# A change to a kernel

A Trainium2 kernel in Tile for eight cores. Each change is traced through the code before it is run; then its result is given, and at the end why.

## The inputs

From the reference program:

~~~python
kernel_name = 'mk_adj_preln_d2_adj_r2_608ef7'
_drawn_inputs = setup_float32
def setup_float32(seed: int=0):
    np.random.seed(seed)
    _w = jnp.asarray
    def _rec_inputs():
        import jax
        import jax.numpy as jnp
        _gk = jax.random.key(0)
        x = -0.0002928 + 1 * jax.random.normal(jax.random.fold_in(_gk, 1), (4096, 256), jnp.float32)
        _a = jax.random.bernoulli(jax.random.fold_in(_gk, 2), 0.000976562, (4096, 4096))
        _a = jnp.logical_or(_a, jnp.swapaxes(_a, -1, -2))
        _a = jnp.logical_or(_a, jnp.eye(4096, dtype=bool))
        _af = _a.astype(jnp.float32)
        adj = _af
        return (x, adj)
    x, adj = _rec_inputs()
    def _L0_gnn_setup():
        import jax, jax.numpy as jnp
        import numpy as np
        N = 4096
        D = 256
        L = 2
        NEG_SLOPE = 0.01
        def _gat_layer(x, W, adj):
            proj = x @ W
            Wh, Ws = jnp.split(proj, 2, axis=-1)
            scores = Wh @ Ws.T
            a = jax.nn.softmax(scores, axis=-1) * adj
            out = a @ Wh
            out = out + x
            return jax.nn.leaky_relu(out, NEG_SLOPE)
        key = jax.random.key(0)
        k1, k2, k3 = jax.random.split(key, 3)
        inputs = jax.random.normal(k1, (N, D), dtype=jnp.float32)
        adj = jax.random.randint(k2, (N, N), 0, 2).astype(jnp.float32)
        W_stack = jax.random.normal(k3, (L, D, 2 * D), dtype=jnp.float32) * (1.0 / np.sqrt(D))
        return {'inputs': inputs, 'adj': adj, 'W_stack': W_stack}
    _L0_gnn_all = _L0_gnn_setup()
    _L0_gnn_in = {k: v for k, v in _L0_gnn_all.items() if k in ('W_stack',)}
    del _L0_gnn_all
    def _L1_gnn_setup():
        import jax, jax.numpy as jnp
        import numpy as np
        N = 4096
        IN_C = 256
        OUT_C = 256
        key = jax.random.key(0)
        k1, k2, k3 = jax.random.split(key, 3)
        adj_matrix = jax.random.uniform(k1, (N, N), dtype=jnp.float32)
        x = jax.random.uniform(k2, (N, IN_C), dtype=jnp.float32)
        weight = jax.random.uniform(k3, (IN_C, OUT_C), dtype=jnp.float32) / 4 - 0.125
        return {'x': x, 'adj_matrix': adj_matrix, 'weight': weight}
    _L1_gnn_all = _L1_gnn_setup()
    _L1_gnn_in = {k: v for k, v in _L1_gnn_all.items() if k in ('weight',)}
    del _L1_gnn_all
    return {'x': x, 'adj': adj, 'L0_gnn_W_stack': _L0_gnn_in['W_stack'], 'L1_gnn_weight': _L1_gnn_in['weight']}
def setup_float32(seed=0):
    import zlib
    import numpy as np
    out = dict(_drawn_inputs(seed))
    spreads = {}
    factors = {'L0_gnn_W_stack': 3.848}
    for name, (base, spread) in spreads.items():
        noise = np.random.default_rng([zlib.crc32(name.encode()), seed]).standard_normal(out[name].shape)
        drawn = base * np.exp(spread * noise) if base else spread * noise
        out[name] = jnp.asarray(drawn.astype(out[name].dtype))
    for name, factor in factors.items():
        out[name] = (out[name] * factor).astype(out[name].dtype)
    return out
def setup_inputs():
    return {k: jnp.asarray(v).astype(jnp.bfloat16) for k, v in setup_float32(0).items()}
~~~

## The kernel

This version passes the check below.

~~~python
from contextlib import ExitStack
import concourse.bass as bass
import concourse.tile as tile
from concourse import mybir
BF = mybir.dt.bfloat16
HF = mybir.dt.float16
F32 = mybir.dt.float32
AF = mybir.ActivationFunctionType
ALU = mybir.AluOpType
AX = mybir.AxisListType
ET = mybir.EngineType
N, D, R, T = 4096, 256, 8, 4
P = 128
EPS = 1e-5
SLOPE = 0.01
def input_shard_spec():
    rows = (("core_a", "core_b", "hbm"), None)
    return {"x": rows, "adj": rows}
def kernel(tc, ins, outs):
    nc = tc.nc
    out = outs[0]
    with ExitStack() as es_:
        pool = lambda name, bufs: es_.enter_context(tc.sbuf_pool(name=name, bufs=bufs))
        pspool = lambda name, bufs: es_.enter_context(tc.psum_pool(name=name, bufs=bufs))
        const, keep, work, ework = pool("const", 1), pool("keep", 1), pool("work", 2), pool("ework", 3)
        adjp, small, snd_p, hTp = pool("adjp", 4), pool("small", 3), pool("snd_p", 4), pool("hTp", 4)
        ps_s, ps_t, ps_o = pspool("ps_s", 4), pspool("ps_t", 2), pspool("ps_o", 2)
        kv = [[keep.tile([P, R, 512], HF, name=f"kv{l}_{c}") for c in range(T)] for l in range(2)]
        gg = [keep.tile([P, R, D], HF, name=f"gg{c}") for c in range(T)]
        og = [kv[0][c][:, 0:4, :].rearrange("p a (b f) -> p (a b) f", b=2).bitcast(BF) for c in range(T)]
        cc = es_.enter_context(tc.collective(
            replica_groups=[list(range(R))], shared_outs=[a[:] for a in (*kv[0], *kv[1], *gg)], sems=16,
        ))
        es_.enter_context(tc.manual_schedule(engines={ET.PE, ET.DVE, ET.Activation, ET.Pool, ET.SP}))
        nc.scalar.preload_act_table_set("natural_log_exp_and_others")
        x0 = keep.tile([P, T, D], BF, name="x0")
        nc.sync.dma_start(out=x0[:], in_=ins["x"].rearrange("(t p) d -> p t d", p=P))
        wst = [const.tile([P, 2, 512], BF, name=f"wst{l}") for l in range(2)]
        wv = ins["L0_gnn_W_stack"].rearrange("l (k p) e -> l p k e", p=P)
        nc.sync.dma_start(out=wst[0][:], in_=wv[0])
        adj = [None] * T
        def load_adj(t, q=None, h=None):
            q = q or nc.gpsimd
            if h != 1:
                adj[t] = adjp.tile([P, N], BF, name="adj")
            src = ins["adj"][t * P:(t + 1) * P, :]
            if h is None:
                q.dma_start(out=adj[t][:], in_=src)
                return
            cut = lambda a: a.rearrange("p (r h f) -> p r h f", r=R, h=2)[:, :, h, :]
            q.dma_start(out=cut(adj[t][:]), in_=cut(src))
        load_adj(0, nc.sync)
        load_adj(1, nc.sync, 0)
        zw = const.tile([P, 512], BF, name="zw")
        nc.vector.memset(zw[:], 0.0)
        ident = const.tile([P, P], BF, name="ident")
        nc.gpsimd.memset(ident[:], 0.0)
        nc.gpsimd.affine_select(
            out=ident[:], in_=ident[:], compare_op=ALU.not_equal, fill=1.0, base=0,
            pattern=[[-1, P]], channel_multiplier=1,
        )
        identh = const.tile([P, P], HF, name="identh")
        nc.vector.tensor_copy(identh[:], ident[:])
        eps_t = const.tile([P, 1], F32, name="eps_t")
        nc.vector.memset(eps_t[:], EPS)
        warm = ps_o.tile([P, 512], F32, name="o")
        def keep_warm(k):
            for _ in range(k):
                nc.tensor.matmul(warm[:], zw[:, 0:P], zw[:], start=True, stop=True)
        keep_warm(9)
        at = [[keep.tile([P, R, P], BF, name=f"at{t}_{c}") for c in range(T)] for t in range(T)]
        resid = [[keep.tile([P, D], HF, name=f"res{t}") for t in range(T)]] * 2
        xr = [keep.tile([P, D], F32, name=f"xr{t}") for t in range(T)]
        qt = [[keep.tile([P, 2, P], HF, name=f"qt{t}") for t in range(T)]] * 2
        yown = [keep.tile([P, D], HF, name=f"yown{t}") for t in range(T)]
        dinv = keep.tile([P, T], F32, name="dinv")
        ldinv = keep.tile([P, T], F32, name="ldinv")
        deg = keep.tile([P, T], F32, name="deg")
        degh = keep.tile([P, T, 4], F32, name="degh")
        nc.vector.memset(degh[:], 0.0)
        def bcast(dst, src, sem):
            dst = dst if isinstance(dst, bass.AP) else dst[:]
            inc = cc.remote_dma_broadcast_einops(dst, src[:], remote_sem=cc.sems[sem], repeat="R p f -> S p R f")
            cc.wait_inc(cc.sems[sem], inc, acquire=[dst])
        def proj_a(l, t, early=False):
            tp = ps_s.tile([P, 2, P], HF, name="s") if early else ps_t.tile([P, 2, P], HF, name="tp")
            for k in range(2):
                nc.tensor.transpose(tp[:, k, :], resid[l][t][:, k * P:(k + 1) * P], identh[:])
            hT = hTp.tile([P, 2, P], HF, name="hT")
            nc.vector.tensor_copy(hT[:], tp[:])
            return hT
        def proj_b(l, t, hT, early=False):
            pj = ps_s.tile([P, 512], F32, name="s") if early else ps_t.tile([P, 512], F32, name="tp")
            for k in range(2):
                nc.tensor.matmul(pj[:, 0:D], hT[:, k, :], wst[l][:, k, 0:D], start=k == 0, stop=k == 1)
            for m in range(2):
                for k in range(2):
                    nc.tensor.matmul(
                        pj[:, D + m * P:D + (m + 1) * P], wst[l][:, k, D + m * P:D + (m + 1) * P], hT[:, k, :],
                        start=k == 0, stop=k == 1,
                    )
            snd = snd_p.tile([P, 512], HF, name="snd")
            nc.scalar.activation(out=snd[:], in_=pj[:], func=AF.Copy)
            bcast(kv[l][t], snd, l * T + t)
            return snd
        def proj_c(l, t, snd):
            tq = ps_t.tile([P, 2, P], HF, name="tp")
            for k in range(2):
                nc.tensor.transpose(tq[:, k, :], snd[:, k * P:(k + 1) * P], identh[:])
            nc.vector.tensor_copy(qt[l][t][:], tq[:])
        def adj_tr(t, c, dve=False):
            tp = ps_t.tile([P, R, P], BF, name="tp")
            for r in range(R):
                o = r * 512 + c * P
                nc.tensor.transpose(tp[:, r, :], adj[t][:, o:o + P], ident[:])
            if dve:
                nc.vector.tensor_copy(at[t][c][:], tp[:])
            else:
                nc.scalar.activation(out=at[t][c][:], in_=tp[:], func=AF.Copy)
        mv = small.tile([P, T, 2], F32, name="mv0")
        lv = small.tile([P, T], F32, name="lv0")
        sc = small.tile([P, T], F32, name="sc0")
        cent = [work.tile([P, D], F32, name="f32p" if t % 2 else "f32w") for t in range(T)]
        def ln_bn(t):
            bst = small.tile([P, 6], F32, name="ln_st")
            nc.vector.bn_stats(out=bst[:], in_=x0[:, t, :])
            nc.vector.bn_aggr(out=mv[:, t, :], in_=bst[:])
        def ln_rstd(a, b):
            nc.scalar.activation(out=lv[:, a:b], in_=mv[:, a:b, 1], func=AF.Ln, bias=eps_t[:])
            nc.scalar.activation(out=sc[:, a:b], in_=lv[:, a:b], func=AF.Exp, scale=-0.5)
        def ln_cent(t):
            nc.vector.tensor_scalar(
                out=cent[t][:], in0=x0[:, t, :], scalar1=mv[:, t, 0:1], scalar2=0.0, op0=ALU.subtract, op1=ALU.max
            )
        def ln_mul(t):
            nc.vector.tensor_scalar(out=resid[0][t][:], in0=cent[t][:], scalar1=sc[:, t:t + 1], scalar2=None, op0=ALU.mult)
        ln_bn(0)
        ln_rstd(0, 1)
        ln_cent(0)
        ln_bn(1)
        ln_mul(0)
        hT0 = proj_a(0, 0, True)
        ln_bn(2)
        ln_bn(3)
        ln_rstd(1, T)
        snds = [proj_b(0, 0, hT0, True)]
        keep_warm(7)
        for t in range(1, T):
            ln_cent(t)
        for t in range(1, T):
            ln_mul(t)
        hTs = [proj_a(0, t, True) for t in range(1, T)]
        proj_c(0, 0, snds[0])
        for t in range(1, T):
            snds.append(proj_b(0, t, hTs[t - 1], True))
            if t > 1:
                proj_c(0, t - 1, snds[t - 1])
        load_adj(1, h=1)
        load_adj(2)
        nc.gpsimd.dma_start(out=wst[1][:], in_=wv[1])
        wg = const.tile([P, 2, D], BF, name="wg")
        nc.gpsimd.dma_start(out=wg[:], in_=ins["L1_gnn_weight"].rearrange("(k p) e -> p k e", p=P))
        load_adj(3)
        adj_tr(0, 0)
        da = [keep.tile([P, D], F32, name=f"da{t}") for t in (1, 2)]
        djunk = const.tile([P, 1024], BF, name="djunk")
        djunk2 = const.tile([P, 1024], BF, name="djunk2")
        def degree_dve(t, h):
            nc.vector.tensor_scalar(
                out=djunk[:], in0=adj[t][:, h * 1024:(h + 1) * 1024], scalar1=1.0, scalar2=0.0,
                op0=ALU.mult, op1=ALU.add, accum_out=degh[:, t, h:h + 1],
            )
        def degree_act(t, h):
            nc.scalar.activation(
                out=djunk2[:], in_=adj[t][:, h * 1024:(h + 1) * 1024], func=AF.Copy, accum_out=degh[:, t, h:h + 1]
            )
        def degree_pool(t, b):
            a = da[t - 1]
            nc.gpsimd.tensor_tensor(
                out=a[:], in0=adj[t][:, 0:D] if b == 1 else a[:], in1=adj[t][:, b * D:(b + 1) * D], op=ALU.add
            )
        st = {}
        def s_stage(l, t, c):
            s = [ps_s.tile([P, 512], F32, name="s") for _ in range(2)]
            if (l, t) not in st:
                st[l, t] = dict(nm=small.tile([P, T], F32, name="nm"), ls=small.tile([P, 2 * T], F32, name="ls"), obs=[], n=0)
            d = st[l, t]
            i = d["n"]
            d["n"] += 1
            nm = d["nm"]
            hm = small.tile([P, 2], F32, name="hm")
            for h in range(2):
                for k in range(2):
                    nc.tensor.matmul(
                        s[h][:], qt[l][t][:, k, :],
                        kv[l][c][:, h * 4:(h + 1) * 4, D + k * P:D + (k + 1) * P], start=k == 0, stop=k == 1,
                    )
                nc.vector.reduce_max(hm[:, h:h + 1], s[h][:], axis=AX.X, negate=True)
            nc.vector.tensor_tensor(out=nm[:, i:i + 1], in0=hm[:, 0:1], in1=hm[:, 1:2], op=ALU.min)
            e = [ework.tile([P, 512], HF, name=f"e{h}") for h in range(2)]
            for h in range(2):
                nc.scalar.activation(
                    out=e[h][:], in_=s[h][:], func=AF.Exp, bias=nm[:, i:i + 1], accum_out=d["ls"][:, h * T + i:h * T + i + 1]
                )
            return e
        def t_stage(l, t, c, e):
            tp = ps_t.tile([P, R, P], HF, name="tp")
            for r in range(R):
                nc.tensor.transpose(tp[:, r, :], e[r // 4][:, (r % 4) * P:(r % 4 + 1) * P], identh[:])
            pt = ework.tile([P, R, P], HF, name="pt")
            nc.vector.tensor_tensor(out=pt[:], in0=tp[:], in1=at[t][c][:], op=ALU.mult)
            return pt
        def o_stage(l, t, c, pt):
            o = ps_o.tile([P, D], F32, name="o")
            for r in range(R):
                nc.tensor.matmul(o[:], pt[:, r, :], kv[l][c][:, r, 0:D], start=r == 0, stop=r == R - 1)
            obs = st[l, t]["obs"]
            if len(obs) < T - 1 or t < 2:
                ob = work.tile([P, D], F32, name=f"ob{len(obs)}")
                nc.scalar.activation(out=ob[:], in_=o[:], func=AF.Copy)
                obs.append(ob)
                return None
            return o
        def weights_a(l, t):
            d = st[l, t]
            d["nmin"] = small.tile([P, 1], F32, name="nmin")
            nc.vector.tensor_reduce(out=d["nmin"][:], in_=d["nm"][:], axis=AX.X, op=ALU.min)
            d["w"] = small.tile([P, 2, T], F32, name="w")
            for h in range(2):
                nc.scalar.activation(out=d["w"][:, h, :], in_=d["nm"][:], func=AF.Exp, scale=-1.0, bias=d["nmin"][:])
        def weights_b(l, t):
            d = st[l, t]
            junk = small.tile([P, 2 * T], F32, name="junk")
            lt = small.tile([P, 1], F32, name="lt")
            nc.vector.scalar_tensor_tensor(
                out=junk[:], in0=d["w"][:].rearrange("p h c -> p (h c)"), scalar=1.0, in1=d["ls"][:],
                op0=ALU.mult, op1=ALU.mult, accum_out=lt[:],
            )
            rl = small.tile([P, 1], F32, name="rl")
            nc.vector.reciprocal(rl[:], lt[:])
            wl = small.tile([P, T], F32, name="wl")
            nc.vector.tensor_scalar(out=wl[:], in0=d["w"][:, 0, :], scalar1=rl[:], scalar2=None, op0=ALU.mult)
            d["wl"] = wl
            d["acc"] = resid[l][t]
        def partial(l, t, i):
            d = st[l, t]
            na = hTp.tile([P, D], F32, name="acc")
            if t >= 2 and i == T - 2:
                nc.vector.scalar_tensor_tensor(
                    out=na[:], in0=d["obs"][i][:], scalar=d["wl"][:, i:i + 1], in1=d["acc"][:], op0=ALU.mult, op1=ALU.add
                )
            else:
                ob = d["obs"][i]
                nc.gpsimd.tensor_scalar(
                    out=ob[:], in0=ob[:], scalar1=d["wl"][:, i:i + 1], scalar2=0.0, op0=ALU.mult, op1=ALU.add
                )
                nc.gpsimd.tensor_tensor(out=na[:], in0=ob[:], in1=d["acc"][:], op=ALU.add)
            d["acc"] = na
        def finish(l, t, o):
            d = st[l, t]
            if o is None:
                pre = d["acc"]
            else:
                pre = work.tile([P, D], F32, name="f32p")
                nc.vector.scalar_tensor_tensor(
                    out=pre[:], in0=o[:], scalar=d["wl"][:, T - 1:T], in1=d["acc"][:], op0=ALU.mult, op1=ALU.add
                )
            if l == 0:
                nc.vector.scalar_tensor_tensor(out=resid[1][t][:], in0=pre[:], scalar=SLOPE, in1=pre[:], op0=ALU.mult, op1=ALU.max)
                return
            xo = work.tile([P, D], F32, name="f32w")
            if t >= 2:
                nc.vector.scalar_tensor_tensor(out=xo[:], in0=pre[:], scalar=SLOPE, in1=pre[:], op0=ALU.mult, op1=ALU.max)
                nc.vector.tensor_tensor(out=xr[t][:], in0=xo[:], in1=x0[:, t, :], op=ALU.add)
            else:
                nc.scalar.activation(out=xo[:], in_=pre[:], func=AF.Relu, scale=1.0 - SLOPE)
                nc.gpsimd.tensor_scalar(out=pre[:], in0=pre[:], scalar1=SLOPE, scalar2=0.0, op0=ALU.mult, op1=ALU.add)
                nc.gpsimd.tensor_tensor(out=pre[:], in0=pre[:], in1=x0[:, t, :], op=ALU.add)
                nc.gpsimd.tensor_tensor(out=xr[t][:], in0=xo[:], in1=pre[:], op=ALU.add)
        def finish_f(t):
            d = st[1, t]
            bst = small.tile([P, 6], F32, name="ln_st")
            nc.vector.bn_stats(out=bst[:], in_=xr[t][:])
            mv = small.tile([P, 2], F32, name="g_mv")
            nc.vector.bn_aggr(out=mv[:], in_=bst[:])
            lv = small.tile([P, 1], F32, name="g_lv")
            nc.scalar.activation(out=lv[:], in_=mv[:, 1:2], func=AF.Ln, bias=eps_t[:])
            sc = small.tile([P, 1], F32, name="g_sc")
            nc.scalar.activation(out=sc[:], in_=lv[:], func=AF.Exp, scale=-0.5, bias=ldinv[:, t:t + 1])
            d["g"] = (mv, sc)
        def finish_g(t):
            mv, sc = st[1, t]["g"]
            nb = small.tile([P, 1], F32, name="g_nb")
            nc.vector.scalar_tensor_tensor(out=nb[:], in0=mv[:, 0:1], scalar=-1.0, in1=sc[:], op0=ALU.mult, op1=ALU.mult)
            g = work.tile([P, D], HF, name="g")
            nc.scalar.activation(out=g[:], in_=xr[t][:], func=AF.Relu, scale=sc[:], bias=nb[:])
            return g
        def y_a(t, g):
            tp = ps_t.tile([P, 2, P], HF, name="tp")
            for k in range(2):
                nc.tensor.transpose(tp[:, k, :], g[:, k * P:(k + 1) * P], identh[:])
            gT = hTp.tile([P, 2, P], HF, name="hT")
            nc.vector.tensor_copy(gT[:], tp[:])
            return gT
        def y_b(t, gT):
            py = ps_t.tile([P, D], F32, name="tp")
            for k in range(2):
                nc.tensor.matmul(py[:], gT[:, k, :], wg[:, k, :], start=k == 0, stop=k == 1)
            nc.scalar.activation(out=yown[t][:], in_=py[:], func=AF.Copy)
            bcast(gg[t], yown[t], 8 + t)
        order = ((0, 0), (1, 0), (0, 1), (1, 1), (0, 2), (1, 2), (0, 3), (2, 0), (1, 3), (2, 1), (2, 2), (2, 3))
        items = [(l, *a) for l in range(2) for a in (*order, *((3, c) for c in range(T)))]
        last_of = {(l, t): max(n for n, i in enumerate(items) if i[:2] == (l, t)) for l in range(2) for t in range(T)}
        zt = [None] * T
        def z_own(t):
            zt[t] = ps_s.tile([P, D], F32, name="s")
            nc.tensor.matmul(zt[t][:], identh[:], yown[t][:], start=True, stop=False)
        def z_part(t, c):
            for r in range(R):
                nc.tensor.matmul(
                    zt[t][:], at[t][c][:, r, :], gg[c][:, r, :], start=False, stop=c == T - 1 and r == R - 1
                )
        def z_fin(t):
            rl = work.tile([P, D], F32, name="f32w")
            nc.scalar.activation(out=rl[:], in_=zt[t][:], func=AF.Relu, scale=dinv[:, t:t + 1])
            fo = work.tile([P, D], BF, name="fo")
            nc.vector.tensor_tensor(out=fo[:], in0=rl[:], in1=xr[t][:], op=ALU.add)
            bcast(og[t], fo, 12 + t)
            nc.sync.dma_start(out=out.rearrange("(r t p) d -> t p r d", r=R, t=T)[t], in_=og[t])
        dq = [(t, h) for t in range(1, T) for h in range(4)]
        aq = [(t, c) for t in range(2, T) for c in range(T)]
        NI = len(items)
        es, pts = {}, {}
        es[0] = s_stage(*items[0])
        proj_c(0, 3, snds[3])
        adj_tr(1, 0, True)
        es[1] = s_stage(*items[1])
        adj_tr(0, 1, True)
        adj_tr(1, 1, True)
        dq = [(t, b) for t in (1, 2) for b in range(1, N // D)]
        def t_step(n):
            pts[n] = t_stage(*items[n], es.pop(n))
        stages = []
        def run_stages():
            ready = list(stages)
            stages.clear()
            for kind, t_, arg in ready:
                if kind[0] == "w":
                    stages.append((kind[1:], t_, arg))
                elif kind == "l":
                    l_, t_ = t_
                    finish(l_, t_, None)
                    stages.append((("wa", "wwf")[l_], t_, None))
                elif kind == "a":
                    stages.append(("b", t_, proj_a(1, t_)))
                elif kind == "b":
                    stages.append(("c", t_, proj_b(1, t_, arg)))
                elif kind == "c":
                    proj_c(1, t_, arg)
                elif kind == "f":
                    stages.append(("g", t_, finish_f(t_)))
                elif kind == "g":
                    stages.append(("wya", t_, finish_g(t_)))
                elif kind == "ya":
                    stages.append(("yb", t_, y_a(t_, arg)))
                else:
                    y_b(t_, arg)
        ends = {last_of[k]: k for k in last_of}
        for n in range(NI + 1):
            lt_prev, lt_cur, lt_next = ends.get(n - 1), ends.get(n), ends.get(n + 1)
            run_stages()
            if lt_next:
                weights_a(*lt_next)
            if lt_cur:
                weights_b(*lt_cur)
                partial(*lt_cur, 0)
                partial(*lt_cur, 1)
            if n < 2:
                t_step(n)
                adj_tr(0, n + 2, n == 1)
                degree_dve(0, 2 * n)
                degree_dve(0, 2 * n + 1)
            if n + 2 < NI:
                es[n + 2] = s_stage(*items[n + 2])
            if 2 <= n < NI:
                t_step(n)
            run_stages()
            if n >= 31:
                z_own(n - 31)
                z_part(n - 31, 0)
            if n >= 1:
                if lt_prev and lt_prev[1] >= 2:
                    partial(*lt_prev, T - 2)
                o = o_stage(*items[n - 1], pts.pop(n - 1))
                if lt_cur and lt_cur[1] < 2:
                    partial(*lt_cur, T - 2)
                if o is not None:
                    finish(*lt_prev, o)
                    stages.append((("wa", "f")[lt_prev[0]], lt_prev[1], None))
                elif lt_prev:
                    partial(*lt_prev, T - 1)
                    stages.append(("wl", lt_prev, None))
            if 1 <= n < 3:
                adj_tr(1, n + 1)
            if n >= 5 and aq:
                adj_tr(*aq.pop(0), n % 2 == 0)
            for _ in range(2):
                if n >= 3 and dq:
                    degree_pool(*dq.pop(0))
            if 12 <= n < 16:
                (degree_dve if n % 2 else degree_act)(3, n - 12)
            if n == 22:
                for t in (1, 2):
                    nc.vector.reduce_sum(degh[:, t, 0:1], da[t - 1][:], axis=AX.X)
                nc.vector.reduce_sum(deg[:], degh[:], axis=AX.X)
                d1 = small.tile([P, T], F32, name="d1")
                nc.scalar.activation(out=d1[:], in_=deg[:], func=AF.Ln, bias=1.0)
                nc.scalar.activation(out=dinv[:], in_=d1[:], func=AF.Exp, scale=-0.5)
                nc.scalar.activation(out=ldinv[:], in_=d1[:], func=AF.Copy, scale=-0.5)
        finish_f(T - 1)
        g3 = finish_g(T - 1)
        z_part(0, 1)
        z_part(1, 1)
        gT3 = y_a(T - 1, g3)
        z_part(0, 2)
        y_b(T - 1, gT3)
        z_part(1, 2)
        z_own(2)
        z_own(3)
        for c in range(3):
            z_part(2, c)
        for t in range(3):
            z_part(t, 3)
            z_fin(t)
        for c in range(4):
            z_part(3, c)
        z_fin(3)
~~~

## The check

Each version is built for the chip and then run in the instruction-level simulator with its race detector on. The run must end, and the outputs must be finite and agree with the reference within bounds. A version can fail by a data race, a semaphore race, a deadlock, NaN or inf, wrong values, a read of memory that it has not written, or a refusal by the build. The simulator fills memory that was never written with NaN and refuses most reads of bytes that still belong to an earlier tile. Tile gives a tile its slot at its first write; tiles of one tag take their slots in the order in which the code first writes them, while other ready work may be reordered; a deadlock over slots is found when the kernel is built.

## Change 1, to the kernel above

~~~diff
--- before.py
+++ after.py
@@ -179,6 +179,7 @@
             nc.gpsimd.tensor_tensor(
                 out=a[:], in0=adj[t][:, 0:D] if b == 1 else a[:], in1=adj[t][:, b * D:(b + 1) * D], op=ALU.add
             )
+        direct = ((0, T - 1), (1, T - 2), (1, T - 1))
         st = {}
         def s_stage(l, t, c):
             s = [ps_s.tile([P, 512], F32, name="s") for _ in range(2)]
@@ -215,7 +216,7 @@
             for r in range(R):
                 nc.tensor.matmul(o[:], pt[:, r, :], kv[l][c][:, r, 0:D], start=r == 0, stop=r == R - 1)
             obs = st[l, t]["obs"]
-            if len(obs) < T - 1 or t < 2:
+            if len(obs) < T - 1 or (l, t) not in direct:
                 ob = work.tile([P, D], F32, name=f"ob{len(obs)}")
                 nc.scalar.activation(out=ob[:], in_=o[:], func=AF.Copy)
                 obs.append(ob)
@@ -245,7 +246,7 @@
         def partial(l, t, i):
             d = st[l, t]
             na = hTp.tile([P, D], F32, name="acc")
-            if t >= 2 and i == T - 2:
+            if (l, t) == (1, T - 1) and i == T - 2:
                 nc.vector.scalar_tensor_tensor(
                     out=na[:], in0=d["obs"][i][:], scalar=d["wl"][:, i:i + 1], in1=d["acc"][:], op0=ALU.mult, op1=ALU.add
                 )
@@ -267,7 +268,10 @@
                 )
             if l == 0:
                 nc.vector.scalar_tensor_tensor(out=resid[1][t][:], in0=pre[:], scalar=SLOPE, in1=pre[:], op0=ALU.mult, op1=ALU.max)
-                return
+            else:
+                d["pre"] = pre
+        def finish_x(t):
+            pre = st[1, t]["pre"]
             xo = work.tile([P, D], F32, name="f32w")
             if t >= 2:
                 nc.vector.scalar_tensor_tensor(out=xo[:], in0=pre[:], scalar=SLOPE, in1=pre[:], op0=ALU.mult, op1=ALU.max)
@@ -350,7 +354,12 @@
                 elif kind == "l":
                     l_, t_ = t_
                     finish(l_, t_, None)
+                    if l_:
+                        finish_x(t_)
                     stages.append((("wa", "wwf")[l_], t_, None))
+                elif kind == "x":
+                    finish_x(t_)
+                    stages.append(("g", t_, finish_f(t_)))
                 elif kind == "a":
                     stages.append(("b", t_, proj_a(1, t_)))
                 elif kind == "b":
@@ -360,7 +369,7 @@
                 elif kind == "f":
                     stages.append(("g", t_, finish_f(t_)))
                 elif kind == "g":
-                    stages.append(("wya", t_, finish_g(t_)))
+                    stages.append(("ya" if t_ == 2 else "wya", t_, finish_g(t_)))
                 elif kind == "ya":
                     stages.append(("yb", t_, y_a(t_, arg)))
                 else:
@@ -389,19 +398,19 @@
                 z_own(n - 31)
                 z_part(n - 31, 0)
             if n >= 1:
-                if lt_prev and lt_prev[1] >= 2:
+                if lt_prev == (1, T - 1):
                     partial(*lt_prev, T - 2)
                 o = o_stage(*items[n - 1], pts.pop(n - 1))
-                if lt_cur and lt_cur[1] < 2:
+                if lt_cur and lt_cur != (1, T - 1):
                     partial(*lt_cur, T - 2)
                 if o is not None:
                     finish(*lt_prev, o)
-                    stages.append((("wa", "f")[lt_prev[0]], lt_prev[1], None))
+                    stages.append((("wa", "wx")[lt_prev[0]], lt_prev[1], None))
                 elif lt_prev:
                     partial(*lt_prev, T - 1)
                     stages.append(("wl", lt_prev, None))
-            if 1 <= n < 3:
-                adj_tr(1, n + 1)
+            if 3 <= n < 5:
+                adj_tr(1, n - 1)
             if n >= 5 and aq:
                 adj_tr(*aq.pop(0), n % 2 == 0)
             for _ in range(2):
@@ -417,21 +426,25 @@
                 nc.scalar.activation(out=d1[:], in_=deg[:], func=AF.Ln, bias=1.0)
                 nc.scalar.activation(out=dinv[:], in_=d1[:], func=AF.Exp, scale=-0.5)
                 nc.scalar.activation(out=ldinv[:], in_=d1[:], func=AF.Copy, scale=-0.5)
+        finish_x(T - 1)
         finish_f(T - 1)
         g3 = finish_g(T - 1)
         z_part(0, 1)
         z_part(1, 1)
+        z_part(0, 2)
         gT3 = y_a(T - 1, g3)
-        z_part(0, 2)
+        z_own(2)
         y_b(T - 1, gT3)
         z_part(1, 2)
-        z_own(2)
-        z_own(3)
-        for c in range(3):
-            z_part(2, c)
-        for t in range(3):
+        z_part(2, 0)
+        z_part(2, 1)
+        for t in range(2):
             z_part(t, 3)
             z_fin(t)
+        z_part(2, 2)
+        z_part(2, 3)
+        z_fin(2)
+        z_own(3)
         for c in range(4):
             z_part(3, c)
         z_fin(3)
~~~

### Trace

1. The hunks in order.
 - `direct = ((0, T - 1), (1, T - 2), (1, T - 1))`: pairs whose last `o` stays in PSUM.
 - `o_stage`: the `ob` copy is now taken unless the pair is in `direct`; touches tags ob0 to ob3 and ps_o.
 - `partial`: the DVE form is now only for (1,3); the rest go to Pool; tag acc.
 - `finish` is split: layer 1 leaves `d["pre"]`, and `finish_x(t)` writes xo (f32w) and xr[t].
 - `run_stages`: "l" calls `finish_x` for layer 1; a new kind "x"; "g" of t=2 goes straight to "ya".
 - Main loop: times of `partial(T-2)`, "wx" for "f", and `adj_tr(1, n - 1)` at n=3,4.
 - Tail: `finish_x(T-1)` is added and z_own/z_part/z_fin are reordered; ps_s tag s, sems 8 to 15.

2. Item numbers. Layer 0: 0 (0,0), 1 (1,0), 2 (0,1), 3 (1,1), 4 (0,2), 5 (1,2), 6 (0,3), 7 (2,0), 8 (1,3), 9 (2,1), 10 (2,2), 11 (2,3), then 12 to 15 for t=3. Layer 1 adds 16. Ends: 6, 8, 11, 15, 22, 24, 27, 31; NI=32.

3. Does `partial` ever index an `obs` not yet appended? For (0,2), n=11 runs partials 0 and 1; obs[0] came from item 7 at n=8 and obs[1] from item 9 at n=10. `o_stage(*items[10])` at n=11 appends obs[2], and only then does `if lt_cur and lt_cur != (1, T - 1)` call partial 2. At n=12 item 11 meets `(l, t) not in direct`, appends ob3, returns None, and `partial(*lt_prev, T - 1)` reads obs[3]. For (0,3), obs[2] comes at n=15 before partial 2, and at n=16 `o` is returned to `finish`. (1,2) does the same at n=27 and 28. (1,3) has partials 0 and 1 at n=31, item 30's obs[2] later at n=31, and partial 2 at n=32 by `lt_prev == (1, T - 1)`, ahead of `finish`. Every pair sums four terms once.

4. Are the operands legal on Pool? `ob` is a work tile, wl a small tile, acc starts as resid; all SBUF. The Trainium skill's PSUM page bars Pool from PSUM, and `o` in PSUM is read only by DVE in `finish` or ACT in `o_stage`. The DVE read in `finish` has one PSUM input, the limit that page gives.

5. Can the acc tag (4 slots) block? (0,0) takes slots 0 to 3, its last read by finish at n=8. (0,1) takes 0 and 1 at n=8, 2 after that finish, 3 at n=9; finish at n=10. (0,2) takes 0, 1, 2 at n=11 and 3 at n=12; its finish runs at n=13. (0,3) takes 0, 1, 2 at n=15, read out by n=16. (1,0) takes 3, 0, 1 at n=22 and 2 at n=23. (1,1) takes 3, 0, 1 at n=24 and 2 at n=25; the reader of (1,0)'s slot 2, `finish_x` in "l", sits in n=24. (1,2) takes 3, 0, 1; (1,3) takes 2, whose last use is n=26, then 3 and 0. Each slot's last reader stands earlier in the code than its next writer, so no engine queue can face a wait on its own later work.

6. The ob tags have two slots. ob2: (0,0) n=5, (0,1) n=6, (0,2) n=11, (0,3) n=15, (1,0) n=21; the slots' readers are n=6, 8, 11. ob3 now also serves (0,2) at n=12, with (0,0)'s ob3 read at n=7. ob0's third write at n=8 follows its read at n=6. No gap there.

7. f32p: the pre of (1,2) is written at n=28 and held until "x". "wx" becomes "x" in the first run of n=29, and the second run does `finish_x(2)`. The next f32p tile, (1,3)'s at n=32, takes (0,3)'s slot, read at n=16. f32w's xo is written and read inside `finish_x`, so it rotates plainly.

8. Does every path set `d["pre"]` before `finish_x` and xr before `finish_f`? "l" calls finish then `finish_x`, then "wwf". (1,2): finish at n=28, `finish_x` and `finish_f` at n=29, `finish_g` in run 1 of n=30, `y_a` in run 2, `y_b(2)` in run 1 of n=31. (1,3): finish at n=32; its "wx" is never popped, and the tail's explicit `finish_x(T - 1)` replaces it. `y_b(0)` falls at n=28 and `y_b(1)` at n=30, so no other stage is left over. `finish_x` uses only pre, xo, x0, xr and t, all in scope.

9. Later layer-1 input: (0,2) now takes "wl". `finish` at n=13, proj_a in run 2 of n=14, proj_b with its broadcast in run 1 of n=15, proj_c in run 2. kv[1][2] is first read by item 20, s_stage at n=18; qt[1][2] by item 23 at n=21. qt is shared between layers, and the last layer 0 use, item 11's s_stage, is at n=9, before the overwrite. resid[1][2] overwrites the shared resid tile after partial 0 read it at n=11. (0,3) broadcasts at n=18, and kv[1][3] is first read at n=20. All producers precede readers on every core, so there is no cross-core cycle.

10. Is at[1][2] still written in time? `adj_tr(1, n - 1)` gives (1,2) at n=3 and (1,3) at n=4. t_step(5) at n=5 reads at[1][2], t_step(8) reads at[1][3]. Both close by two or more trips.

11. Tail accumulation. z_own(0), z_part(0,0) at n=31; z_own(1), z_part(1,0) at n=32. Then (0,1), (1,1), (0,2), y_a, z_own(2), y_b, (1,2), (2,0), (2,1), (0,3), (1,3), (2,2), (2,3), z_own(3), (3,0..3). Each t has one start, c=0..3 once, and stop at c=3 before its z_fin. The open groups interleave, and the skill's PSUM page says a first matmul clears bits over its whole bank; each zt has its own ps_s tile, padded to a bank, and four slots hold four zt. The slots belonged to items 30 and 31, read out by reduce_max and Exp at n=28 and 29. yown[2] is written at n=31, yown[3] in y_b before z_own(3).

12. Could z_part(0,2) before `y_a(3)` make cores wait in a ring? It needs gg[2] from every core, sent by y_b(2) at n=31, and that send depends on no peer's gg. gg[3] goes out before any z_part(t,3).

13. og aliases kv[0]. A core sends og only after z_part(t,3), which needs gg[3] from all cores, each sent after its layer 0 reads ended at n=16. The broadcasts keep order 12 to 15, each semaphore being used once, so that reuse stays covered. How the collective issues its ready signals is not shown.

14. Weighing: nothing found fails. The sums keep their order, in F32. The riskiest new access is `finish_x(T - 1)` reading the held pre of a split finish, closed by `d["pre"] = pre` at n=32 and the f32p slot count. Next is kv[1][2] being sent one trip later, closed by its first reader at n=18. The forecast is a pass.

Verdict before the run: it passes the check (chance of passing: 93 in 100).

### Result

The version passed the check.

## Why change 1 passed

A near version read memory that it had not written, or went out of bounds:

~~~text
concourse.bass_interp.WorkerFailure: Worker process crashed during simulation: 1 (exit code 1), 2 (exit code 1), 3 (exit code 1), 4 (exit code 1), 5 (exit code 1), 8 (exit code 1)
Worker 1 raised RuntimeError: Attempt to read data for sbuf tensor yown3_206 (id: 58) accessed memory that's uninitialized
(The other workers' errors are in this exception's `raised`, and on stderr.)
~~~

From that version to this one:

~~~diff
--- before.py
+++ after.py
@@ -435,5 +435,4 @@
         gT3 = y_a(T - 1, g3)
         z_own(2)
-        z_own(3)
         y_b(T - 1, gT3)
         z_part(1, 2)
@@ -446,4 +445,5 @@
         z_part(2, 3)
         z_fin(2)
+        z_own(3)
         for c in range(4):
             z_part(3, c)
~~~

The place that could most easily have broken is the rearranged tail. `z_own(3)` starts zt[3] with a matmul that reads `yown[3]`. The only writer of that tile is the `nc.scalar.activation(out=yown[t][:], in_=py[:], func=AF.Copy)` inside `y_b`, and for t=3 that call is `y_b(T - 1, gT3)`. Here `z_own(3)` stands after `z_fin(2)`, well behind `y_b`, so the copy is an earlier write and the matmul waits for it. `z_own(2)` may stand before `y_b(T - 1, gT3)`, because `y_b(2)` already ran at n=31.

The near version differs only in `z_own(3)`: it follows `z_own(2)` directly, ahead of `y_b(T - 1, gT3)`. No earlier write to `yown[3]` then exists for the matmul to depend on, and the tile is a once-allocated `keep` tile that nothing else fills. Worker 1's message says this: `yown3_206` "accessed memory that's uninitialized".

The rule comes from the code's order and the message: a read gets a data edge from a write only if the code places that write before it.

On a chip. No chip run of this version is shown, and a pass in the simulator leaves that open.

The trace in hindsight. The forecast was right. Step 11 decided it: "yown[3] in y_b before z_own(3)" is the order whose loss stops the near version. Step 14 did not rank that access; it named the held pre of `finish_x(T - 1)` and the later kv[1][2] as the riskiest. The recounts of ends, slots and trips agree with the code. Step 13 left open how the collective issues its ready signals, which no printed line shows; the pass shows only that the simulator met no fault there.

To carry over. When a tail is reordered to start an accumulation early, check for each moved call that the tile it reads has its writer earlier in the code for that same index: `z_own(2)` could precede `y_b(T - 1, gT3)`, `z_own(3)` could not.
